# A change to a kernel

A Trainium2 kernel in raw Bass. Each change is traced through the code before it is run; then its result is given, and at the end why.

## The inputs

From the reference program:

~~~python
kernel_name = 'mk_gnn_ffn_d2_gnn_r8_6d3f58'
~~~

The reference program's inputs, by name, type and shape:

~~~text
x: float32 [1250, 512]
src: int32 [41250]
dst: int32 [41250]
edge_attr_512: float32 [41250, 512]
L0_gnn_Wm: float32 [512, 512]
L0_gnn_bm: float32 [512]
L0_gnn_Wu: float32 [512, 1024]
L0_gnn_bu: float32 [512]
L0_gnn_gamma: float32 [512]
L0_gnn_beta: float32 [512]
L0_ffn_router_w: float32 [8, 512]
L0_ffn_w1_all: float32 [8, 256, 512]
L0_ffn_b1_all: float32 [8, 256]
L0_ffn_w2_all: float32 [8, 512, 256]
L0_ffn_b2_all: float32 [8, 512]
L1_gnn_eps: float32 []
L1_gnn_W1: float32 [512, 1024]
L1_gnn_b1: float32 [1024]
L1_gnn_g1: float32 [1024]
L1_gnn_be1: float32 [1024]
L1_gnn_W2: float32 [1024, 512]
L1_gnn_b2: float32 [512]
L1_gnn_g2: float32 [512]
L1_gnn_be2: float32 [512]
L1_ffn_gfc1_w: float32 [512, 512]
L1_ffn_gfc1_b: float32 [512]
L1_ffn_gfc2_w: float32 [8, 512]
L1_ffn_gfc2_b: float32 [8]
L1_ffn_W1: float32 [256, 512]
L1_ffn_b1: float32 [256]
L1_ffn_W2: float32 [512, 256]
L1_ffn_b2: float32 [512]
L1_ffn_ln_g: float32 [512]
L1_ffn_ln_b: float32 [512]
L1_ffn_tv_W1: float32 [8, 256, 512]
L1_ffn_tv_b1: float32 [8, 256]
L1_ffn_tv_W2: float32 [8, 512, 256]
L1_ffn_tv_b2: float32 [8, 512]
L1_ffn_tv_ln_g: float32 [8, 512]
L1_ffn_tv_ln_b: float32 [8, 512]
~~~

## The kernel

This version passes the check below. Parts that the changes do not touch are left out, as marked.

~~~python
from contextlib import ExitStack
import concourse.bass as bass
from concourse import mybir
F32 = mybir.dt.float32
F32R = mybir.dt.float32r
F16 = mybir.dt.float16
BF16 = mybir.dt.bfloat16
I32 = mybir.dt.int32
U32 = mybir.dt.uint32
ALU = mybir.AluOpType
ACT = mybir.ActivationFunctionType
AX = mybir.AxisListType.X
P = 128
NODES, D, EDGES = 1250, 512, 41250
# ... lines 15 to 20 stand in the diff
TABLE = BATCHES + 7
ROWS_IN = BATCHES + SLOTS
NPAD = 1280
SRC_PAD = 1250
QSTEP = 2000
STEPS = 64
VISITS_MAX = (BATCHES * STEPS + 2) // SLOTS
HOT = 32
SIDE = 26
MAIN = 112
TO_INT = 12582912.0
EXPERTS, FF = 8, 256
# ... lines 33 to 41 left out
BANKS = 8
CHUNK = 384
SUB = CHUNK // P
PARTS = -(-NODES // CHUNK)
# ... lines 46 to 57 stand in the diff
                  ("be2", 4), ("gfc1_b", 4)]:
    VEC[_name] = (_at, _at + _n)
    _at += _n
NVEC = _at
def psum_jobs():
# ... lines 63 to 65 left out
    for t in range(TILES + LAG):
        if t < TILES:
            jobs.append(("update", t))
        jobs += [("router", g) for g, (_, at, _) in enumerate(GROUPS) if at == t]
        jobs += [("rank", g) for g, (_, _, at) in enumerate(GROUPS) if at == t]
        jobs += [("index", g) for g, (_, _, at) in enumerate(GROUPS) if at + 1 == t]
# ... lines 72 to 79 left out
    jobs += [("gates",)] + [("rows", r) for r in range(3)] + [("b1m",)]
# ... lines 81 to 100 left out
def gnn_ffn_kernel(nc, a, out, counts, picked_rows, expert_rows):
    job_number = psum_jobs()
    norm_number = norm_calls()
    with ExitStack() as ctx:
        def sb(name, shape, dt=F32):
            return ctx.enter_context(nc.sbuf_tensor(name, shape, dt))
# ... lines 107 to 113 stand in the diff
        late = sb("late", [P, TILES * NPAD])
        U = sb("U", [P, 8 * NODES])
        W = sb("W", [P, 8192])
        rows = sb("rows", [P, 3, D])
        with nc.sbuf_tensor("hi", [P, GROUP, D], F32R) as hi, nc.sbuf_tensor("lo", [P, GROUP, D], F32R) as lo:
            pass
        spare = sb("spare", [P, 2 * GROUP * D])
        ident = sb("ident", [P, P])
        vec = sb("vec", [P, NVEC])
        small = sb("small", [P, 208])
        rng = sb("rng", [2, TABLE + 8], I32)
        AT3 = AT[0:TP, :].rearrange("p (s n) -> p s n", s=TILES)
        ATX = late[0:TP, :].rearrange("p (s n) -> p s n", s=TILES)
        def view(region, at, parts, *shape):
            n = 1
            for s in shape:
                n *= s
            v = region[0:parts, at:at + n]
            if len(shape) == 2:
                return v.rearrange("p (a b) -> p a b", a=shape[0])
            return v
        X = view(XR, 0, TP, TILES, D)
        ZT = view(U, 0, P, KT, NPAD)
        UP = KT * NPAD
        def slot_view(region, at, n, s):
            return region[:, at + s * n:at + (s + 1) * n]
        edge_rows = [XR[:, 0:GROUP * D], XR[:, GROUP * D:2 * GROUP * D], spare[:, 0:GROUP * D]]
        src_hot = [slot_view(spare, 2048, 250, s).bitcast(BF16).rearrange("p (j n) -> p j n", j=GROUP) for s in range(SLOTS)]
        key_hot = [slot_view(spare, 2800, 400, s).bitcast(BF16).rearrange("p (j n) -> p j n", j=GROUP) for s in range(SLOTS)]
# ... lines 143 to 145 left out
        NT = TABLE * GROUP
        idx = W[:, 6144:6144 + 2 * NT].bitcast(I32)
        quot = view(W, 6848, P, NT)
        dst_f = view(U, UP, P, NT)
        src_f = view(U, UP + 352, P, NT)
        key_all = view(U, UP + 704, P, TABLE, 2 * GROUP)
        src_rem = view(U, UP + 1408, P, NT)
# ... lines 153 to 178 left out
        pick_row = view(W, 7396 + 748, TP, PICKS)
# ... lines 180 to 191 left out
        rw = route(680, 2, TILES)
# ... lines 193 to 196 left out
        tri = sb("tri", [TP, TP], BF16)
        ones_b = sb("ones_b", [TP, TP], BF16)
        moe_n = sb("moe_n", [1, EXPERTS + 14], I32)
        iota8 = sb("iota8", [TP, EXPERTS])
        router_w = sb("router_w", [P, KT, EXPERTS])
        UT = view(U, 0, P, 8, NODES)
        eyeps = view(U, UP + 4700, TP, TP)
        w_msg = view(W, 0, P, KT, D)
        joint = [w_msg[:, :, i * P:(i + 1) * P] for i in range(KT)]
        w_upd = view(W, 2048, P, 8, D)
        upd = [view(U, UP + s * D, TP, D) for s in range(2)]
        act_out = [view(U, UP + (2 + s) * D, TP, D) for s in range(2)]
        bias_part = [view(W, 3072 + s * D, TP, D) for s in range(2)]
        moe_w1 = [U[:, UP + 2048:UP + 2048 + W1_COLS], W[:, 4096:4096 + W1_COLS]]
        moe_w2 = [view(W, s * 1024, P, 2, D) for s in range(2)]
        tok = [view(spare, s * SUB * D, P, SUB, D) for s in range(2)]
        HTf = HT[:, :, :].rearrange("p k n -> p (k n)")
        h0T = [view(HTf, t * KT * TP, P, KT, TP) for t in range(TILES)]
        own = [view(U, 7849 + t * D, TP, D) if t < 4 else view(HTf, (t - 4) * D, TP, D) for t in range(TILES)]
        h1T = [view(HTf, 3072 + t % RING * KT * TP, P, KT, TP) for t in range(TILES)]
# ... lines 217 to 223 stand in the diff
        gfc1 = view(late, 8192, P, KT, D)
        ffn_w1 = view(late, 10240, P, KT * FF)
        ffn_w2 = view(late, 11264, P, 2 * D)
        tv_w2 = view(W, 0, P, EXPERTS, 2 * D)
        tv_rows = view(U, UP, EXPERTS + 1, FF + 3 * D)
        gfc2 = view(U, UP + 1800, P, KT, EXPERTS)
        gfc2_b = view(U, UP + 1840, 1, EXPERTS)
        gB9 = view(U, UP + 1900, EXPERTS + 1, 2, TP)
        ghmB = view(U, 4000, P, KT, P)
        ffn_hidden = view(U, 0, P, 2, NODES)
        hi_half, lo_half = (v[:, :, :].rearrange("p a (b d) -> p (a b) d", b=2) for v in (hi, lo))
        psum = [ctx.enter_context(nc.psum_tensor(f"psum{b}", [P, 512], F32)) for b in range(BANKS)]
        ln_st = sb("ln_st", [TP, TILES, 6])
        ln_mv = sb("ln_mv", [TP, TILES, 2])
        ln_rs = sb("ln_rs", [TP, TILES])
        ln_ve = sb("ln_ve", [TP, TILES])
        ln_nb = sb("ln_nb", [TP, TILES])
        bn_scale = sb("bn_scale", [P, 12])
        bn_shift = sb("bn_shift", [P, 12])
        deg_inv = sb("deg_inv", [TP, TILES])
        rng_f = sb("rng_f", [2, TABLE])
        zeros = sb("zeros", [P, D], BF16)
        one_r = sb("one_r", [P, P], F32R)
# ... lines 247 to 269 left out
        idx_in, x_in, vec_in, wmsg_in, wupd_in, rows_in = (sem(n) for n in (
# ... lines 271 to 273 left out
        tables = sem("tables")
        table_T = sem("table_T")
# ... lines 276 to 279 left out
        rows_landed = [sem(f"edge_rows_landed{s}") for s in range(SLOTS)]
        keys_ready = [sem(f"keys_ready{s}") for s in range(SLOTS)]
        hot_ready = [sem(f"hot_ready{s}") for s in range(SLOTS)]
        sums_full = [sem(f"sums_full{s}") for s in range(SLOTS)]
        sums_copied = [sem(f"sums_copied{s}") for s in range(SLOTS)]
        sums_T = [sem(f"sums_T{s}") for s in range(SLOTS)]
        counts_full = [sem(f"counts_full{s}") for s in range(SLOTS)]
        flushed = [sem(f"flushed{s}") for s in range(SLOTS)]
# ... lines 288 to 292 left out
        dummy_set, h1_stored, placed, picked = sem("dummy_set"), sem("h1_stored"), sem("placed"), sem("picked")
# ... lines 294 to 305 left out
        gathered = [sem(f"gathered{t}") for t in range(TILES)]
        cover_ready, cover_full = sem("cover_ready"), sem("cover_full")
        counts_done, counts_safe, counts_stored, counts_restored = (sem(n) for n in (
            "counts_done", "counts_safe", "counts_stored", "counts_restored"))
        converted = {n: sem(f"converted_by_{n}") for n in ("act", "dve", "pool")}
# ... lines 311 to 316 stand in the diff
        logits_in, exp_done, carried = sem("logits_in"), sem("exp_done"), sem("carried")
        xh_done, bias_done = sem("xh_done"), sem("bias_done")
        over_ready = sem("over_ready")
# ... lines 320 to 328 left out
        class Place:
            def __init__(self, eng, with_base=False):
                self.eng = eng
                self.batch, self.step, self.steps, self.more = (
                    eng.alloc_register(n) for n in ("batch", "step", "steps", "more"))
                eng.reg_mov(self.batch, 0)
                eng.reg_mov(self.step, 0)
                self.load()
            def at(self):
                return self.eng.snap(self.batch, min_val=0, max_val=ROWS_IN - 1)
            def load(self):
                self.eng.reg_load(self.steps, rng[0:1, bass.ds(self.at(), 1)])
            def advance(self):
                eng = self.eng
                eng.reg_add(self.step, self.step, 1)
                eng.reg_sub(self.more, self.steps, self.step)
                eng.reg_alu(self.more, self.more, 1, ALU.min)
                eng.reg_mul(self.step, self.step, self.more)
                eng.reg_add(self.batch, self.batch, 1)
                eng.reg_sub(self.batch, self.batch, self.more)
                self.load()
        def rounds(eng):
            eng.wait_ge(rng_ready, 1)
            return eng.value_load(rng[0:1, TABLE:TABLE + 1], min_val=BATCHES // SLOTS, max_val=VISITS_MAX)
# ... lines 353 to 356 left out
        class Chunk:
# ... lines 358 to 364 left out
            def load(self):
                at = self.eng.snap(self.expert, min_val=0, max_val=EXPERTS + 8)
# ... lines 367 to 377 left out
            def advance(self):
                eng = self.eng
                eng.reg_add(self.part, self.part, 1)
                eng.reg_sub(self.more, self.parts, self.part)
                eng.reg_alu(self.more, self.more, 1, ALU.min)
                eng.reg_mul(self.part, self.part, self.more)
                eng.reg_add(self.expert, self.expert, 1)
                eng.reg_sub(self.expert, self.expert, self.more)
                self.load()
        def chunk_rounds(eng):
            eng.wait_ge(chunks_ready, 1)
            return eng.value_load(moe_n[0:1, EXPERTS + 11:EXPERTS + 12], min_val=EXPERTS // 2 - 1, max_val=CHUNKS_MAX // 2 - 1)
# ... lines 390 to 397 left out
        def bank(job):
            return psum[Q(job) % BANKS]
# ... lines 400 to 403 left out
        def half_slot(eng, layer, k):
            n = layer * 2 * TILES + k
            if n >= 2 * GROUP:
                eng.wait_ge(split_used, n - 2 * GROUP + 1)
            return n % (2 * GROUP)
        block = ctx.enter_context(nc.Block())
        @block.sync
        def _(sp):
            def load_rows(s, first):
                sp.dma_start(edge_rows[s], a["edge_attr"][bass.ds(first, GROUP * P), :]
                             .rearrange("(p j) d -> p (j d)", j=GROUP)).then_inc(rows_landed[s], 16)
            sp.dma_start(idx, a["edges"]).then_inc(idx_in, 16)
# ... lines 416 to 428 stand in the diff
                for s in range(SLOTS):
                    if not (isinstance(i, int) and i == 0):
                        sp.wait_ge(sums_full[s], i)
                    if not (isinstance(i, int) and i == 0 and s == 0):
                        load_rows(s, sp.snap(place.at() * (GROUP * P)))
# ... lines 434 to 439 stand in the diff
                    sp.dma_start(router_w[:, :, :], a["router_w"]).then_inc(landed["router_w"], 16)
            with sp.Fori(SIDE, n_rounds) as i:
                one_round(i)
            sp.wait_ge(over_ready, 1)
            over_reg = sp.alloc_register("over")
            sp.reg_load(over_reg, over)
            many = sp.snap(over_reg, min_val=0, max_val=1)
# ... lines 447 to 450 left out
            sp.sem_inc(counts_safe, 1)
            with sp.If(many > 0):
                for s in range(TILES):
# ... lines 454 to 464 stand in the diff
                sp.dma_start(moe_w2[s], a["moe_w2"][bass.ds(e, 1), :, :, :].rearrange("e p k f -> p (e k) f")).then_inc(moe_in[s], 16)
            for t in range(TILES):
                if t == TILES - 1:
# ... lines 468 to 476 stand in the diff
            load_weights(1, ahead.weights())
            ahead.advance()
            with sp.Fori(0, rest) as i:
                for s in range(2):
                    expert = ahead.weights()
                    sp.wait_ge(moe_copied[s], i * 3 + (3 + s))
                    load_weights(s, expert)
                    ahead.advance()
# ... lines 485 to 493 stand in the diff
            full(sp, ("gin", 1, NC3 - 1, 1))
            sp.dma_start(gfc1, a["gfc1"]).then_inc(landed["tv_w1"], 16)
            sp.dma_start(tv_w1, a["tv_w1"]).then_inc(landed["tv_w1"], 16)
# ... lines 497 to 503 left out
            for t in range(TILES):
# ... lines 505 to 508 left out
                sp.dma_start(out[t * TP:t * TP + MAIN, :], X[0:MAIN, t, :]).then_inc(stored, 16)
                sp.dma_start(out[t * TP + MAIN:(t + 1) * TP, :], X[MAIN:TP, t, :]).then_inc(stored, 16)
            sp.wait_ge(stored, 32 * TILES)
        @block.gpsimd
        def _(pl):
            pl.memset(U[:, 0:KT * NPAD], 0.0).then_inc(zeroed, 1)
# ... lines 515 to 517 left out
            pl.affine_select(out=ident[:, :], in_=ident[:, :], compare_op=ALU.not_equal, fill=1.0, base=0,
                             pattern=[[-1, P]], channel_multiplier=1).then_inc(consts, 1)
            pl.iota(step_base, pattern=[[WIN, STEPS]], base=0, channel_multiplier=0,
                    allow_small_or_imprecise_dtypes=True).then_inc(consts, 1)
            pl.iota(iota_src, pattern=[[1, TP]], base=0, channel_multiplier=0,
                    allow_small_or_imprecise_dtypes=True).then_inc(consts, 1)
            pl.iota(iota_key, pattern=[[QSTEP, TILES], [1, WIN]], base=0, channel_multiplier=0,
                    allow_small_or_imprecise_dtypes=True).then_inc(consts, 1)
            pl.iota(iota_dst, pattern=[[1, HOT]], base=0, channel_multiplier=0,
                    allow_small_or_imprecise_dtypes=True).then_inc(consts, 1)
            pl.iota(iota8[:, :], pattern=[[1, EXPERTS]], base=0, channel_multiplier=0,
                    allow_small_or_imprecise_dtypes=True).then_inc(consts, 1)
            pl.memset(tri[:, :], 1.0).then_inc(pool, 1)
            pl.memset(ones_b[:, :], 1.0).then_inc(pool, 1)
            pl.memset(moe_n[:, :], 1).then_inc(pool, 1)
# ... lines 533 to 539 stand in the diff
            pl.wait_ge(vec_in, 32)
            pl.tensor_scalar(eps1, eps_in, 1.0, None, ALU.add).then_inc(pool, 1)
            def inv_std(name, i):
                pl.wait_ge(var_ready, norm_number[name, i] + 1)
# ... lines 544 to 548 left out
            def scale_and_shift(name, t):
                inv_std(name, t)
                pl.wait_ge(inv_std_ready, norm_number[name, t] + 1)
                pl.tensor_scalar(ln_nb[:, t:t + 1], ln_mv[:, t, 0:1], ln_rs[:, t:t + 1], -1.0, ALU.mult, ALU.mult).then_inc(shift_ready, 1)
            for t in range(TILES):
                scale_and_shift("h0", t)
            pl.wait_ge(counts_safe, 1)
            for s in range(TILES):
                if CONVERT[s] == "pool":
# ... lines 558 to 564 stand in the diff
            pl.wait_ge(degrees_known, 1)
            for t in range(TILES + 1):
                if t < TILES:
                    if t >= 2:
                        pl.wait_ge(own_ready, t - 1)
                    pl.tensor_scalar(bias_part[t % 2], joint_b, has_edge[:, t:t + 1], None, ALU.mult).then_inc(bias_parts, 1)
# ... lines 571 to 575 left out
            pl.iota(iota_row, pattern=[[1, P]], base=0, channel_multiplier=0,
                    allow_small_or_imprecise_dtypes=True).then_inc(consts, 1)
            pl.iota(no_row, pattern=[[1, SPARE_COLUMNS]], base=PICK_ROWS, channel_multiplier=0,
# ... lines 579 to 584 left out
            pl.tensor_scalar(eyeps, ident[0:TP, 0:TP], eps1, None, ALU.mult).then_inc(pool, 1)
            def take_list(to, table, chunk, count):
                pl.tensor_copy(to, table[:, bass.ds(chunk.column(), SUB)]).then_inc(listed, 1)
                chunk.advance()
                pl.wait_ge(listed, count)
                pl.sem_inc(passed, 1)
            def gather(s, chunk, count):
                take_list(fetch_list[s], row_index, chunk, count)
                for r in range(SUB):
                    pl.indirect_dma_start(tok[s][:, r, :], None, picked_rows[:, :],
                                          bass.IndirectOffsetOnAxis(ap=fetch_list[s][:, r:r + 1], axis=0)).then_inc(tok_in[s], 16)
# ... lines 596 to 602 stand in the diff
            pl.wait_ge(index_ready, 2)
            def store(s, i, count):
                for r in range(SUB):
# ... lines 606 to 611 left out
                    pl.indirect_dma_start(expert_rows[:, :], bass.IndirectOffsetOnAxis(ap=store_list[s][:, r:r + 1], axis=0),
# ... lines 613 to 622 left out
            for t in range(TILES):
                pl.wait_ge(h2_ready, t + 1)
                pl.tensor_tensor(X[:, t, :], X[:, t, :], H[:, t, :], ALU.add).then_inc(xh_done, 1)
# ... lines 626 to 630 left out
            emptied(pl, ("rows", 0))
            emptied(pl, ("rows", 2))
            for t in range(TILES):
                pl.wait_ge(h3_ready, t + 1)
                emptied(pl, ("h3_T", t))
                pl.tensor_tensor(H[:, t, :], H[:, t, :], rows[0:TP, 0, :], ALU.add).then_inc(bias_done, 1)
                pl.tensor_tensor(X[:, t, :], X[:, t, :], rows[0:TP, 2, :], ALU.add).then_inc(bias_done, 1)
            for t in range(TILES + 1):
                if t < TILES:
                    inv_std("y", t)
                if 1 <= t <= TILES - ADDED_LAST:
                    pl.wait_ge(y_ready, t)
                    pl.tensor_tensor(X[:, t - 1, :], X[:, t - 1, :], H[:, t - 1, :], ALU.add).then_inc(out_ready, 1)
        @block.scalar
        def _(ac):
            ac.wait_ge(dve, 2)
            for at, w, src in ((0, 64, zeros), (64, 1, ones), (65, 63, zeros)):
                nc.scalar.activation(one_r[:, at:at + w], src[:, 0:1].broadcast_to([P, w]), ACT.Copy).then_inc(one_r_set, 1)
            for s in range(TILES):
                nc.scalar.activation(ATX[:, s, :], zeros[0:TP, 0:1].broadcast_to([TP, NPAD]), ACT.Copy).then_inc(zeroed, 1)
# ... lines 651 to 655 left out
            def copy_sums(s, i):
                ac.wait_ge(sums_full[s], i + 1)
                ac.wait_ge(sums_T[s], i + 1)
                nc.scalar.activation(sums[s], psum[s][:, 0:P], ACT.Copy).then_inc(sums_copied[s], 1)
            def split_half(layer, k):
                r, s = divmod(k, TILES)
                at = half_slot(ac, layer, k)
                if layer * 2 * TILES + k >= 2 * GROUP:
                    ac.wait_ge(split_lo, layer * 2 * TILES + k - 2 * GROUP + 1)
                nc.scalar.activation(hi_half[0:TP, at, :], H[:, s, r * 256:(r + 1) * 256], ACT.Copy).then_inc(split_hi, 1)
            n_rounds = rounds(ac)
            for i in range(SIDE):
                for s in range(SLOTS):
# ... lines 669 to 675 left out
                    if v == OWN_AT - 1:
                        ac.wait_ge(side_full, KT + 1)
                        nc.scalar.activation(joint_b, psum[6][0:TP, :], ACT.Copy).then_inc(side_copied, 1)
                    if OWN_AT <= v < OWN_AT + OWN * TILES and (v - OWN_AT) % OWN == OWN - 1:
                        t = (v - OWN_AT) // OWN
                        ac.wait_ge(side_full, KT + 2 + t)
                        nc.scalar.activation(own[t], psum[6][0:TP, :], ACT.Copy).then_inc(side_copied, 1)
# ... lines 683 to 693 left out
            for k in range(2 * GROUP):
                split_half(0, k)
                if k == 1:
                    for s in range(TILES):
                        if CONVERT[s] == "act":
                            to, ex = in_place(s)
                            nc.scalar.activation(to, ex, ACT.Copy).then_inc(converted["act"], 1)
# ... lines 701 to 788 left out
            for t in range(TILES):
                ac.wait_ge(y_scaled, t + 1)
                ac.wait_ge(inv_std_ready, norm_number["y", t] + 1)
                nc.scalar.activation(H[:, t, :], H[:, t, :], ACT.Identity, scale=ln_rs[:, t:t + 1],
                                     bias=no_bias[0:TP, :]).then_inc(y_ready, 1)
        @block.vector
        def _(ve):
            for s in range(SLOTS):
                ve.sem_inc(flushed[s], 1)
            steps = [0]
            def did(ins):
                steps[0] += 1
                ins.then_inc(dve, 1)
            def settle():
                ve.wait_ge(dve, steps[0])
            def chain(ins):
                did(ins)
                settle()
# ... lines 807 to 810 left out
            def normalize(dst, src, name, t):
                ve.wait_ge(inv_std_ready, norm_number[name, t] + 1)
                return nc.vector.tensor_scalar(dst, src, ln_mv[:, t, 0:1], ln_rs[:, t:t + 1], ALU.subtract, ALU.mult)
            did(nc.vector.memset(ones[:, :], 1.0))
            did(nc.vector.memset(zeros[:, :], 0.0))
            did(nc.vector.memset(g9[:, :], 1.0))
            did(nc.vector.memset(no_bias, 0.0))
            did(nc.vector.memset(lnc[:, :], 1.0 - EXPERTS * MERGE))
            settle()
            did(nc.vector.memset(lnc[0:EXPERTS, :], MERGE))
# ... lines 821 to 861 stand in the diff
                nc.vector.tensor_tensor(src_hot[s], iota_src.unsqueeze(1).broadcast_to([P, GROUP, TP]),
                                        src_rem[:, bass.ds(b * GROUP, GROUP)].unsqueeze(2).broadcast_to([P, GROUP, TP]),
                                        ALU.is_equal)
                ve.wait_ge(keys_ready[s], i + 1)
                for j in range(GROUP):
                    nc.vector.tensor_scalar(key_hot[s][:, j, :], iota_key, keys[s][:, j:j + 1], None, ALU.is_equal)
# ... lines 868 to 877 stand in the diff
                ve.wait_ge(counts_full[s], i + 2)
                into = ATX[:, :, bass.ds(at, WIN)]
                nc.vector.tensor_tensor(into, psum[SLOTS + s][0:TP, 0:TILES * WIN].rearrange("p (q w) -> p q w", q=TILES), into, ALU.add)
                ve.wait_ge(sums_T[s], i + 2)
                into = ZT[:, :, bass.ds(at, WIN)]
                nc.vector.tensor_tensor(into, psum[s][:, P:2 * P].rearrange("p (k w) -> p k w", k=KT)[:, :, 0:WIN], into,
# ... lines 884 to 892 stand in the diff
                                           op0=ALU.is_le, op1=ALU.mult).then_inc(cover_ready, 1)
            ve.wait_ge(zeroed, TILES + 1)
# ... lines 895 to 901 stand in the diff
                if i == 1:
                    ve.wait_ge(cover_full, 1)
                    chain(nc.vector.tensor_reduce(depth, psum[7][0:1, 0:BATCHES], AX, ALU.max))
                    chain(nc.vector.tensor_scalar(depth, depth, float(F32R_SAFE // (GROUP * P)), None, ALU.is_gt))
                    nc.vector.tensor_copy(over, depth).then_inc(over_ready, 1)
                if i < TILES:
                    layer_norm_stats(H[:, i, :], i)
            with ve.Fori(SIDE, n_rounds) as i:
                one_round(i)
            for s in range(SLOTS):
                ve.wait_ge(flushed[s], n_rounds + 1)
            ve.sem_inc(counts_done, 1)
            ve.wait_ge(counts_safe, 1)
            def split_half(layer, k):
                r, s = divmod(k, TILES)
                at = half_slot(ve, layer, k)
                ve.wait_ge(split_hi, layer * 2 * TILES + k + 1)
                nc.vector.tensor_tensor(lo_half[0:TP, at, :], H[:, s, r * 256:(r + 1) * 256],
                                        hi_half[0:TP, at, :].bitcast(F32), ALU.subtract).then_inc(split_lo, 1)
            for k in range(TILES + 5):
                if k < TILES and CONVERT[k] == "dve":
                    to, ex = in_place(k)
                    nc.vector.tensor_copy(to, ex).then_inc(converted["dve"], 1)
# ... lines 925 to 963 left out
            def place(g, ts):
# ... lines 965 to 1055 left out
            nc.vector.tensor_scalar(moe_n[:, EXPERTS + 11:EXPERTS + 12], rounds_f, 1.0, None, ALU.subtract).then_inc(chunks_ready, 1)
# ... lines 1057 to 1064 left out
            nc.vector.tensor_tensor(top_v, top_v, per_node(rtmp), ALU.subtract).then_inc(logits_in, 1)
            rest = chunk_rounds(ve)
            def copy_tokens(s, i):
                for f in range(KT):
                    ve.wait_ge(tok_T[s], i * KT + (f + 1))
                    nc.vector.tensor_copy(tokT[s][:, f, :], psum[f][:, 0:CHUNK]).then_inc(tokT_copied[s], 1)
# ... lines 1071 to 1073 left out
            def copy_out(s, i):
                for r in range(SUB):
# ... lines 1076 to 1079 left out
                    nc.vector.tensor_tensor(moe_o[s][:, r, :], psum[6 + b][:, :], moe_b2[s], ALU.add).then_inc(moe_copied[b], 1)
# ... lines 1081 to 1094 left out
            did(nc.vector.tensor_reduce(rsum, top_v, AX, ALU.add))
            chain(nc.vector.tensor_tensor(rtmp, top_v[:, :, 0], top_v[:, :, 1], ALU.add))
            chain(nc.vector.scalar_tensor_tensor(out=rtmp, in0=rsum, scalar=1e-9, in1=rtmp, op0=ALU.mult, op1=ALU.add))
            chain(nc.vector.reciprocal(rtmp, rtmp))
            for k in range(2):
                did(nc.vector.tensor_tensor(rw[:, k, :], top_v[:, :, k], rtmp, ALU.mult))
# ... lines 1101 to 1109 stand in the diff
                    split_half(1, t - 2)
            for k in range(TILES - 1, 2 * TILES):
                split_half(1, k)
            for name, arr, n_out, normed, off, gv, bv in (("up", UT, 8, up_norm, 0, "g1", "be1"),
                                                          ("down", HT, KT, down_norm, 8, "g2", "be2")):
                for h in range(n_out):
                    for q, (c, w) in enumerate(COLS):
                        emptied(ve, (name, h, q))
                        did(nc.vector.bn_stats(ch_stats[:, 6 * q:6 * q + 6], arr[:, h, c:c + w]))
                    settle()
# ... lines 1120 to 1124 left out
                    chain(nc.vector.tensor_tensor(sc, ch_rstd, vec[:, g0:g0 + 1], ALU.mult))
                    chain(nc.vector.tensor_tensor(sh, ch_mv[:, 0:1], sc, ALU.mult))
                    nc.vector.tensor_tensor(sh, vec[:, b0:b0 + 1], sh, ALU.subtract).then_inc(normed, 1)
            for t in range(TILES):
# ... lines 1129 to 1131 left out
                frees(nc.vector.tensor_tensor(X[:, t, :], bank(job)[0:TP, :], X[:, t, :], ALU.add), job)
                emptied(ve, job)
                layer_norm_stats(X[:, t, :], t)
# ... lines 1135 to 1137 left out
            chain(nc.vector.tensor_reduce(ghm, gsum.rearrange("p (o q) -> p o q", o=KT), AX, ALU.add))
            chain(nc.vector.tensor_scalar(ghm, ghm, 1.0 / NODES, None, ALU.mult))
            nc.vector.tensor_copy(ghmB, ghm.unsqueeze(2).broadcast_to([P, KT, P])).then_inc(ghm_ready, 1)
# ... lines 1141 to 1146 left out
            nc.vector.tensor_copy(gB9[:, 0, :], g9[0:EXPERTS + 1, :].broadcast_to([EXPERTS + 1, TP])).then_inc(g_ready, 1)
# ... lines 1148 to 1153 left out
            for w, tv, ready in merges:
                if ready is w2m_ready:
                    ve.wait_ge(landed["tv_w2"], 16)
                for e in range(EXPERTS):
                    ins = nc.vector.scalar_tensor_tensor(out=w, in0=tv[e], scalar=gB[:, e:e + 1], in1=w,
# ... lines 1159 to 1169 left out
            for t in range(TILES):
# ... lines 1171 to 1178 left out
                nc.vector.scalar_tensor_tensor(out=h, in0=h, scalar=ln_mv[:, t, 0:1], in1=rows[0:TP, 1, :],
                                               op0=ALU.subtract, op1=ALU.mult).then_inc(y_scaled, 1)
            for t in range(TILES - ADDED_LAST, TILES):
                ve.wait_ge(y_ready, t + 1)
                nc.vector.tensor_tensor(X[:, t, :], X[:, t, :], H[:, t, :], ALU.add).then_inc(last_ready, 1)
        @block.tensor
        def _(pe):
# ... lines 1186 to 1188 left out
            def take(job, loops=0):
# ... lines 1190 to 1192 left out
                return psum[n % BANKS]
# ... lines 1194 to 1201 left out
            pe.wait_ge(tables, 1)
            nc.tensor.transpose(psum[0][0:TABLE, 0:P], b_min, ident[:, :])
            nc.tensor.transpose(psum[1][0:TABLE, 0:P], b_max, ident[:, :]).then_inc(table_T, 1)
            pe.wait_ge(tables, 2)
            nc.tensor.matmul(psum[2][:, 0:TABLE], base_wide, ident[0:TABLE, 0:TABLE], start=True, stop=True).then_inc(table_T, 1)
            pe.wait_ge(tables, 3)
            nc.tensor.transpose(psum[3][0:2, 0:TABLE], stat, ident[0:TABLE, 0:TABLE]).then_inc(table_T, 1)
            def beside(v):
                if JOINT_AT <= v < ROW_AT:
                    n, k = divmod(v - JOINT_AT, KT)
                    if v == JOINT_AT:
                        pe.wait_ge(wmsg_in, 16)
                        pe.wait_ge(wupd_in, 16)
                    left, right, ends = w_msg[:, k, n * P:(n + 1) * P], w_upd[:, KT + k, :], KT
                elif ROW_AT <= v < OWN_AT:
                    n, k = KT, v - ROW_AT
                    if k == 0:
                        pe.wait_ge(bmB_ready, 1)
                    left, right, ends = bmB[:, k, 0:TP], w_upd[:, KT + k, :], KT
# ... lines 1221 to 1226 stand in the diff
                        left, right, ends = h0T[t][:, k, :], w_upd[:, k, :], OWN
                    else:
                        pe.wait_ge(rows_in, 16)
                        left, right, ends = ones[0:1, 0:TP], rows[0:1, 0, :], OWN
# ... lines 1231 to 1234 left out
                mm = nc.tensor.matmul(psum[6][0:left.shape[-1], :], left, right, start=(k == 0), stop=(k == ends - 1))
                if k == ends - 1:
                    mm.then_inc(side_full, 1)
            def visit(s, i):
# ... lines 1239 to 1241 left out
                for j in range(GROUP):
                    for f in range(KT):
                        mm = nc.tensor.matmul(psum[s][HOT * f:HOT * (f + 1), 0:P], dst_hot[s][:, j, :],
                                              edge_rows[s][:, j * D + f * P:j * D + (f + 1) * P], start=(j == 0),
                                              stop=(j == GROUP - 1), tile_position=(0, HOT * f))
                mm.then_inc(sums_full[s], 1)
                for j in range(GROUP):
                    mm = nc.tensor.matmul(psum[SLOTS + s][0:TP, 0:TILES * WIN], src_hot[s][:, j, :], key_hot[s][:, j, :],
                                          start=(j == 0), stop=(j == GROUP - 1))
                mm.then_inc(counts_full[s], 1)
                if isinstance(i, int):
                    beside(i * SLOTS + s)
                pe.wait_ge(sums_copied[s], i + 1)
                nc.tensor.transpose(psum[s][:, P:2 * P], sums[s], ident[:, :]).then_inc(sums_T[s], 1)
            n_rounds = rounds(pe)
# ... lines 1257 to 1293 left out
            def degrees_turned():
# ... lines 1295 to 1297 left out
                for t in range(TILES):
                    q, at = divmod(t, 4)
# ... lines 1300 to 1561 left out
def kernel(**inputs):
    import numpy as np
    import concourse.bacc as bacc
    from concourse.bass_utils import run_bass_kernel_spmd
    g = {k: np.asarray(v) for k, v in inputs.items()}
    def kxm(w):
        return np.ascontiguousarray(w.reshape(-1, P, w.shape[1]).transpose(1, 0, 2))
    def by_partition(i, fill):
        last = np.broadcast_to(fill, (TABLE * GROUP * P - EDGES,)).astype(np.int32)
        return np.concatenate([i, last]).reshape(TABLE, P, GROUP).transpose(1, 0, 2).reshape(P, -1)
# ... lines 1572 to 1578 stand in the diff
        "rows": np.stack([g["L0_gnn_bu"], g["L0_gnn_gamma"], g["L0_gnn_beta"]]),
        "vec": np.ascontiguousarray(np.concatenate([cols(g[n]) for n in (
            "L0_gnn_bm", "L1_gnn_b1", "L1_gnn_g1", "L1_gnn_be1", "L1_gnn_b2", "L1_gnn_g2",
            "L1_gnn_be2", "L1_ffn_gfc1_b")], axis=1)),
        "eps": g["L1_gnn_eps"].reshape(1, 1),
        "router_w": kxm(g["L0_ffn_router_w"].T),
        "moe_w1": np.stack([np.concatenate([kxm(w.T).reshape(P, -1), cols(b)], axis=1)
                            for w, b in zip(g["L0_ffn_w1_all"], g["L0_ffn_b1_all"])]),
        "moe_w2": np.stack([kxm(w.T) for w in g["L0_ffn_w2_all"]]),
# ... lines 1588 to 1590 left out
        "gfc2_b": g["L1_ffn_gfc2_b"].reshape(1, EXPERTS),
        "ffn_w1": kxm(g["L1_ffn_W1"].T).reshape(P, -1), "ffn_w2": kxm(g["L1_ffn_W2"].T).reshape(P, -1),
        "tv_w1": np.stack([kxm(w.T).reshape(P, -1) for w in g["L1_ffn_tv_W1"]], axis=1),
        "tv_w2": np.stack([kxm(w.T).reshape(P, -1) for w in g["L1_ffn_tv_W2"]], axis=1),
        "tv_rows": np.concatenate([np.concatenate([g["L1_ffn_tv_" + n], g["L1_ffn_" + n][None]]) for n in (
# ... lines 1596 to 1600 left out
    out = nc.dram_tensor("out", (NODES, D), F32, kind="ExternalOutput").ap()
    counts = nc.dram_tensor("counts", (TP, TILES * NPAD), F32, kind="Internal").ap()
    picked_rows = nc.dram_tensor("picked_rows", (PICK_ROWS, D), F32, kind="Internal").ap()
    expert_rows = nc.dram_tensor("expert_rows", (PICK_ROWS + SPARE_COLUMNS, D), F32, kind="Internal").ap()
    gnn_ffn_kernel(nc, aps, out, counts, picked_rows, expert_rows)
    r = run_bass_kernel_spmd(nc, [{f"in_{n}": v for n, v in f.items()}], core_ids=[0])
    return r.results[0]["out"]
~~~

## The check

Each version is built for the chip and then run in the instruction-level simulator with its race detector on. The run must end, and the outputs must be finite and agree with the reference within bounds. A version can fail by a data race, a semaphore race, a deadlock, NaN or inf, wrong values, a read of memory that it has not written, or a refusal by the build. The simulator fills memory that was never written with NaN and refuses most reads of bytes that still belong to an earlier tile. The race detector takes semaphore waits and drains, with what follows from them, as order. Queue order serves between TensorE's matmuls and transposes, except in the row-tile case below; on another engine it does not order a compute instruction's write after an earlier compute instruction's read, whatever the distance. It also counts as data races, when nothing orders them, two engines on one PSUM bank and 32-partition quadrant, reads included; two matmuls from different row tiles of one tiling mode into one bank and quadrant; and two Pool instructions in which different Q7 cores both read or both write the same 16 partitions, the cores being counted from each operand's start partition. A wait on an engine's compute instruction covers its earlier compute instructions. Most reads of SBUF or PSUM bytes last written under another tensor's name are refused, padding included.

## Change 1, to the kernel above

~~~diff
--- before.py
+++ after.py
@@ -15,6 +15,7 @@
 TILES, TP = 10, 125
 KT = D // P
 GROUP = 4
+X_LOADS = 3
 SLOTS = 3
 WIN = 20
 BATCHES = -(-EDGES // (GROUP * P))
@@ -46,12 +47,12 @@
 COLUMNS = EXPERTS * PARTS * SUB
 SPARE_COLUMNS = COLUMNS + PARTS * SUB
 PICKS = 2 * TILES
-PICK_ROWS = TP * (1 + PICKS)
+PICK_ROWS = P * (1 + PICKS)
 CHUNKS_MAX = EXPERTS + (2 * NODES - EXPERTS) // CHUNK
 W1_COLS = KT * FF + 2
 GROUPS = [(range(0, 3), 5, 6), (range(3, 6), 8, 9), (range(6, 9), 11, 12), (range(9, 10), 12, 12)]
 LAG, RING = 2, 3
-JOINT_AT, ROW_AT, OWN_AT, OWN = 3, 3 + KT * KT, 3 + KT * KT + KT, KT + 1
+JOINT_AT, ROW_AT, OWN_AT, OWN = 6, 6 + KT * KT, 6 + KT * KT + KT, KT + 1
 VEC = {}
 _at = 0
 for _name, _n in [("bm", 4), ("b1", 8), ("g1", 8), ("be1", 8), ("b2", 4), ("g2", 4),
@@ -107,7 +108,8 @@
         def sem(name):
             return ctx.enter_context(nc.semaphore(name))
         XR = sb("X", [P, TILES * D])
-        H = sb("H", [TP, TILES, D])
+        HR = sb("H", [P, TILES, D])
+        H = HR[0:TP, :, :]
         HT = sb("HT", [P, KT, NODES])
         with nc.sbuf_tensor("AT", [P, TILES * NPAD], F32R) as AT:
             pass
@@ -217,7 +219,7 @@
         tokT = [view(HTf, s * KT * CHUNK, P, KT, CHUNK) for s in range(2)]
         hidden = [view(U, s * 2 * CHUNK, P, 2, CHUNK) for s in range(2)]
         moe_o = [view(U, 1536 + s * SUB * D, P, SUB, D) for s in range(2)]
-        back = [view(U, t * 2 * D, TP, 2, D) if t < TILES - 1 else view(HTf, 0, TP, 2, D) for t in range(TILES)]
+        back = [view(U, t * 2 * D, P, 2, D) if t < TILES - 1 else view(HTf, 0, P, 2, D) for t in range(TILES)]
         w1 = view(W, 4096, P, KT, HID)
         w2 = view(W, 0, P, 8, D)
         tv_w1 = view(late, 0, P, EXPERTS, KT * FF)
@@ -311,6 +313,7 @@
         var_ready, inv_std_ready = sem("var_ready"), sem("inv_std_ready")
         bmB_ready = sem("bmB_ready")
         gelu_done, beta_added = sem("gelu_done"), sem("beta_added")
+        pads_set = sem("pads_set")
         degrees_known, bias_parts, own_ready = sem("degrees_known"), sem("bias_parts"), sem("own_ready")
         side_full, side_copied = sem("side_full"), sem("side_copied")
         h1_ready, pair_b1_set = sem("h1_ready"), sem("pair_b1_set")
@@ -416,13 +419,11 @@
             load_rows(0, 0)
             sp.dma_start(vec[:, :], a["vec"]).then_inc(vec_in, 16)
             sp.dma_start(eps_in, a["eps"].broadcast_to([TP, 1])).then_inc(vec_in, 16)
-            x_rows = a["x"].rearrange("(t p) d -> p t d", p=TP)
             def load_x(to):
-                sp.dma_start(to[0:MAIN, :, :], x_rows[0:MAIN, :, :]).then_inc(x_in, 16)
-                sp.dma_start(to[MAIN:TP, :, :], x_rows[MAIN:TP, :, :]).then_inc(x_in, 16)
-            load_x(H)
+                for t in range(0, TILES, GROUP):
+                    sp.dma_start(to[:, t:min(t + GROUP, TILES), :], a["x"][:, t:min(t + GROUP, TILES), :]).then_inc(x_in, 16)
+            load_x(HR)
             sp.dma_start(w_msg, a["w_msg"]).then_inc(wmsg_in, 16)
-            sp.dma_start(w_upd, a["w_upd"]).then_inc(wupd_in, 16)
             n_rounds = rounds(sp)
             place = Place(sp)
             def one_round(i):
@@ -434,6 +435,10 @@
                     place.advance()
             for i in range(SIDE):
                 one_round(i)
+                if i == 0:
+                    sp.dma_start(w_upd[:, KT:2 * KT, :], a["w_upd"][:, KT:2 * KT, :]).then_inc(wupd_in, 16)
+                if i == 2:
+                    sp.dma_start(w_upd[:, 0:KT, :], a["w_upd"][:, 0:KT, :]).then_inc(wupd_in, 16)
                 if i == 3:
                     sp.dma_start(rows[:, :, :], a["rows"].unsqueeze(0).broadcast_to([P, 3, D])).then_inc(rows_in, 16)
                 if i == 6:
@@ -454,11 +459,13 @@
                     wait_converted(sp, s)
                 sp.dma_start(late[0:TP, :], counts).then_inc(counts_restored, 16)
                 sp.wait_ge(counts_restored, 16)
-            load_x(X)
-            sp.dma_start(picked_rows[0:TP, :].rearrange("p (h d) -> p h d", h=2), zeros[0:TP, :].bitcast(F32).unsqueeze(1)
-                         .broadcast_to([TP, 2, D // 2])).then_inc(dummy_set, 16)
+            load_x(XR[:, :].rearrange("p (t d) -> p t d", t=TILES))
+            sp.dma_start(picked_rows[0:P, :].rearrange("p (h d) -> p h d", h=2), zeros[:, :].bitcast(F32).unsqueeze(1)
+                         .broadcast_to([P, 2, D // 2])).then_inc(dummy_set, 16)
+            sp.dma_start(expert_rows[P:PICK_ROWS, :].rearrange("(m p) d -> m p d", p=P)[:, TP:P, :].rearrange("m p (h d) -> m (p h) d", h=2),
+                         zeros[0:PICKS, :].bitcast(F32).unsqueeze(1).broadcast_to([PICKS, 2 * (P - TP), D // 2])).then_inc(pads_set, 16)
             def by_pick(rows):
-                return rows[TP:PICK_ROWS, :].rearrange("(k t p) d -> t p k d", k=2, t=TILES)
+                return rows[P:PICK_ROWS, :].rearrange("(k t p) d -> t p k d", k=2, t=TILES)
             def load_weights(s, e):
                 sp.dma_start(moe_w1[s], a["moe_w1"][bass.ds(e, 1), :, :].rearrange("e p n -> p (e n)")).then_inc(moe_in[s], 16)
                 sp.dma_start(moe_b2[s], a["moe_b2"][bass.ds(e, 1), :].broadcast_to([P, D])).then_inc(moe_in[s], 16)
@@ -468,9 +475,7 @@
                     emptied(sp, ("update", TILES - 1))
                     load_weights(0, 0)
                 sp.wait_ge(h1_ready, t + 1)
-                for at, to in ((0, MAIN), (MAIN, TP)):
-                    sp.dma_start(by_pick(picked_rows)[t, at:to, :, :], H[at:to, t, :].unsqueeze(1).broadcast_to([to - at, 2, D]))\
-                      .then_inc(h1_stored, 16)
+                sp.dma_start(by_pick(picked_rows)[t], HR[:, t, :].unsqueeze(1).broadcast_to([P, 2, D])).then_inc(h1_stored, 16)
             rest = chunk_rounds(sp)
             ahead = Chunk(sp, "ahead")
             ahead.advance()
@@ -485,9 +490,9 @@
             for s in range(2):
                 sp.wait_ge(moe_stored[s], rest * (16 * SUB) + 16 * SUB)
             sp.wait_ge(moe_drained, 1)
+            sp.wait_ge(pads_set, 16)
             for t in range(TILES):
-                for at, to in ((0, MAIN), (MAIN, TP)):
-                    sp.dma_start(back[t][at:to, :, :], by_pick(expert_rows)[t, at:to, :, :]).then_inc(gathered[t], 16)
+                sp.dma_start(back[t], by_pick(expert_rows)[t]).then_inc(gathered[t], 16)
             sp.wait_ge(h2_ready, TILES)
             sp.dma_start(w1, a["w1"]).then_inc(landed["w1"], 16)
             sp.dma_start(w2, a["w2"]).then_inc(landed["w2"], 16)
@@ -533,7 +538,7 @@
             pl.wait_ge(pool, 5)
             pl.affine_select(out=tri[:, :], in_=tri[:, :], compare_op=ALU.is_gt, fill=0.0, base=0,
                              pattern=[[1, TP]], channel_multiplier=-1).then_inc(consts, 1)
-            pl.iota(pick_row, pattern=[[TP, PICKS]], base=TP, channel_multiplier=1,
+            pl.iota(pick_row, pattern=[[P, PICKS]], base=P, channel_multiplier=1,
                     allow_small_or_imprecise_dtypes=True).then_inc(consts, 1)
             pl.iota(chunk_steps, pattern=[[CHUNK, 4]], base=0, channel_multiplier=0,
                     allow_small_or_imprecise_dtypes=True).then_inc(consts, 1)
@@ -558,7 +563,7 @@
                     to, ex = in_place(s)
                     pl.tensor_copy(to, ex).then_inc(converted["pool"], 1)
             pl.wait_ge(rows_in, 16)
-            pl.wait_ge(x_in, 64)
+            pl.wait_ge(x_in, 32 * X_LOADS)
             for t in range(TILES):
                 pl.tensor_tensor(X[:, t, :], X[:, t, :], rows[0:TP, 2, :], ALU.add).then_inc(beta_added, 1)
             pl.wait_ge(side_copied, KT + 1 + TILES)
@@ -596,7 +601,7 @@
             rest = chunk_rounds(pl)
             ahead, done = Chunk(pl, "ahead"), Chunk(pl, "done")
             pl.wait_ge(dummy_set, 16)
-            pl.wait_ge(h1_stored, 32 * TILES)
+            pl.wait_ge(h1_stored, 16 * TILES)
             pl.wait_ge(index_ready, 1)
             gather(0, ahead, 1)
             gather(1, ahead, 2)
@@ -821,41 +826,39 @@
             def by_batch(v):
                 return v.rearrange("p (b j) -> p b j", j=GROUP)
             ve.wait_ge(idx_in, 16)
-            did(nc.vector.tensor_copy(dst_f, idx[:, 0:NT]))
-            chain(nc.vector.tensor_copy(src_f, idx[:, NT:2 * NT]))
+            chain(nc.vector.tensor_copy(dst_f, idx[:, 0:NT]))
             did(nc.vector.tensor_reduce(b_min, by_batch(dst_f), AX, ALU.min))
             nc.vector.tensor_reduce(b_max, by_batch(dst_f), AX, ALU.max).then_inc(tables, 1)
-            chain(nc.vector.tensor_scalar(quot, src_f, 1.0 / TP, 0.5 / TP - 0.5, ALU.mult, ALU.add))
-            chain(nc.vector.tensor_scalar(quot, quot, TO_INT, TO_INT, ALU.add, ALU.subtract))
-            did(nc.vector.scalar_tensor_tensor(out=src_rem, in0=quot, scalar=-float(TP), in1=src_f,
-                                               op0=ALU.mult, op1=ALU.add))
-            did(nc.vector.tensor_scalar(key_all[:, :, 0:GROUP], by_batch(quot), float(QSTEP), None, ALU.mult))
+            did(nc.vector.tensor_copy(src_f, idx[:, NT:2 * NT]))
             low, high, span = stat[:, 1:2], small[0:TABLE, 73:74], small[0:TABLE, 14:15]
             ve.wait_ge(table_T, 1)
             chain(nc.vector.tensor_reduce(low, psum[0][0:TABLE, 0:P], AX, ALU.min))
-            chain(nc.vector.tensor_reduce(high, psum[1][0:TABLE, 0:P], AX, ALU.max))
+            did(nc.vector.tensor_reduce(high, psum[1][0:TABLE, 0:P], AX, ALU.max))
             nc.vector.tensor_copy(base_wide, low.broadcast_to([TABLE, P])).then_inc(tables, 1)
+            settle()
             chain(nc.vector.tensor_tensor(span, high, low, ALU.subtract))
             ve.wait_ge(consts, 6)
             chain(nc.vector.tensor_scalar(above, step_base[0:TABLE, :], span, None, ALU.is_le))
+            ve.wait_ge(tables, 2)
             nc.vector.tensor_reduce(stat[:, 0:1], above, AX, ALU.add).then_inc(tables, 1)
-            ve.wait_ge(table_T, 2)
-            chain(nc.vector.tensor_tensor(key_all[:, :, GROUP:2 * GROUP], by_batch(dst_f),
-                                          psum[2][:, 0:TABLE].unsqueeze(2).broadcast_to([P, TABLE, GROUP]), ALU.subtract))
-            did(nc.vector.tensor_tensor(key_all[:, :, 0:GROUP], key_all[:, :, 0:GROUP], key_all[:, :, GROUP:2 * GROUP], ALU.add))
+            chain(nc.vector.tensor_scalar(quot, src_f, 1.0 / TP, 0.5 / TP - 0.5, ALU.mult, ALU.add))
+            chain(nc.vector.tensor_scalar(quot, quot, TO_INT, TO_INT, ALU.add, ALU.subtract))
             ve.wait_ge(table_T, 3)
             did(nc.vector.tensor_copy(rng[:, 0:TABLE], psum[3][0:2, 0:TABLE]))
             chain(nc.vector.tensor_reduce(visits_f, psum[3][0:1, 0:BATCHES], AX, ALU.add))
             chain(nc.vector.tensor_scalar(visits_f, visits_f, 1.0 / SLOTS, 1.0 / SLOTS, ALU.mult, ALU.add))
             chain(nc.vector.tensor_scalar(visits_f, visits_f, TO_INT, TO_INT, ALU.add, ALU.subtract))
             nc.vector.tensor_copy(rng[0:1, TABLE:TABLE + 1], visits_f).then_inc(rng_ready, 1)
-            n_rounds = rounds(ve)
-            place = Place(ve)
+            did(nc.vector.scalar_tensor_tensor(out=src_rem, in0=quot, scalar=-float(TP), in1=src_f,
+                                               op0=ALU.mult, op1=ALU.add))
+            did(nc.vector.tensor_scalar(key_all[:, :, 0:GROUP], by_batch(quot), float(QSTEP), None, ALU.mult))
+            chain(nc.vector.tensor_tensor(key_all[:, :, GROUP:2 * GROUP], by_batch(dst_f),
+                                          psum[2][:, 0:TABLE].unsqueeze(2).broadcast_to([P, TABLE, GROUP]), ALU.subtract))
+            chain(nc.vector.tensor_tensor(key_all[:, :, 0:GROUP], key_all[:, :, 0:GROUP], key_all[:, :, GROUP:2 * GROUP], ALU.add))
             low_reg = ve.alloc_register("window_low")
             window = [ve.alloc_register(f"window{s}") for s in range(SLOTS)]
-            def hots(s, i):
-                b = place.at()
-                step = ve.snap(place.step, min_val=0, max_val=STEPS - 1)
+            def hots(s, i, place=None):
+                b, step = (place.at(), ve.snap(place.step, min_val=0, max_val=STEPS - 1)) if place else (0, 0)
                 ve.wait_ge(counts_full[s], i + 1)
                 nc.vector.tensor_scalar(keys[s], key_all[:, bass.ds(b, 1), :].rearrange("p b j -> p (b j)"),
                                         step_base[:, bass.ds(step, 1)], None, ALU.subtract).then_inc(keys_ready[s], 1)
@@ -868,10 +871,11 @@
                 nc.vector.tensor_tensor(dst_hot[s], iota_dst.unsqueeze(1).broadcast_to([P, GROUP, HOT]),
                                         keys[s][:, GROUP:2 * GROUP].unsqueeze(2).broadcast_to([P, GROUP, HOT]),
                                         ALU.is_equal).then_inc(hot_ready[s], 1)
-                ve.reg_load(low_reg, rng[1:2, bass.ds(b, 1)])
-                ve.reg_mul(window[s], place.step, WIN)
-                ve.reg_add(window[s], window[s], low_reg)
-                place.advance()
+                if place:
+                    ve.reg_load(low_reg, rng[1:2, bass.ds(b, 1)])
+                    ve.reg_mul(window[s], place.step, WIN)
+                    ve.reg_add(window[s], window[s], low_reg)
+                    place.advance()
             def flush(s, i):
                 at = ve.snap(window[s], min_val=0, max_val=NODES - 1)
                 ve.wait_ge(flushed[s - 1], i + 1 + (s > 0))
@@ -884,9 +888,13 @@
                                         ALU.add).then_inc(flushed[s], 1)
             def one_round(i):
                 for s in range(SLOTS):
-                    hots((s + 1) % SLOTS, i if s < SLOTS - 1 else i + 1)
+                    hots((s + 1) % SLOTS, i if s < SLOTS - 1 else i + 1, place)
                     flush(s, i)
             hots(0, 0)
+            n_rounds = rounds(ve)
+            ve.reg_load(window[0], rng[1:2, 0:1])
+            place = Place(ve)
+            place.advance()
             lows = psum[2][0:BATCHES, 0:BATCHES]
             chain(nc.vector.tensor_scalar(starts_after, lows, stat[0:BATCHES, 1:2], None, ALU.is_ge))
             nc.vector.scalar_tensor_tensor(out=covers, in0=lows, scalar=high[0:BATCHES, :], in1=starts_after,
@@ -895,7 +903,7 @@
             for i in range(SIDE):
                 one_round(i)
                 if i == 0:
-                    ve.wait_ge(x_in, 32)
+                    ve.wait_ge(x_in, 16 * X_LOADS)
                     ve.wait_ge(vec_in, 32)
                     bm = vec[:, VEC["bm"][0]:VEC["bm"][1]]
                     nc.vector.tensor_copy(bmB, bm.unsqueeze(2).broadcast_to([P, KT, P])).then_inc(bmB_ready, 1)
@@ -1101,9 +1109,9 @@
             settle()
             for t in range(TILES + 1):
                 if t < TILES:
-                    ve.wait_ge(gathered[t], 32)
+                    ve.wait_ge(gathered[t], 16)
                     for k in range(2):
-                        chain(nc.vector.scalar_tensor_tensor(out=X[:, t, :], in0=back[t][:, k, :], scalar=rw[:, k, t:t + 1], in1=X[:, t, :],
+                        chain(nc.vector.scalar_tensor_tensor(out=X[:, t, :], in0=back[t][0:TP, k, :], scalar=rw[:, k, t:t + 1], in1=X[:, t, :],
                                                              op0=ALU.mult, op1=ALU.add))
                     layer_norm_stats(X[:, t, :], t)
                 if t >= 2:
@@ -1221,6 +1229,8 @@
                 elif OWN_AT <= v < OWN_AT + OWN * TILES:
                     t, k = divmod(v - OWN_AT, OWN)
                     n = KT + 1 + t
+                    if v == OWN_AT:
+                        pe.wait_ge(wupd_in, 32)
                     if k == 0:
                         pe.wait_ge(h0_copied, t + 1)
                     if k < KT:
@@ -1572,7 +1582,7 @@
     def cols(v):
         return v.reshape(-1, P).T
     f = {
-        "x": g["x"],
+        "x": np.pad(g["x"].reshape(TILES, TP, D).transpose(1, 0, 2), ((0, P - TP), (0, 0), (0, 0))),
         "edges": np.ascontiguousarray(np.concatenate([by_partition(g["dst"], g["dst"][-1]), by_partition(g["src"], SRC_PAD)], axis=1)),
         "edge_attr": np.concatenate([g["edge_attr_512"], np.zeros((ROWS_IN * GROUP * P - EDGES, D), np.float32)]),
         "w_msg": kxm(g["L0_gnn_Wm"]), "w_upd": kxm(g["L0_gnn_Wu"].T),
~~~

### Trace

1. Hunks in order.
- Constants: `X_LOADS = 3`, `PICK_ROWS` from 125\*21 to 128\*21 = 2688, `JOINT_AT` from 3 to 6 with `ROW_AT` 22 and `OWN_AT` 26.
- `HR` is a 128-partition tensor, and `H` is its first 125 rows. `back` goes to 128 partitions. New semaphore `pads_set`.
- SP: `load_x` is three DMAs. `w_upd` becomes two DMAs on `wupd_in`, after rounds 0 and 2. A pad fill of `expert_rows` is added, and each `h1_stored` and `gathered` transfer is one DMA.
- Pool: `pick_row` stride, waits on `x_in` 96 and `h1_stored` 160.
- DVE: the table prologue is reordered, and `hots(0, 0)` moves ahead of `rounds`. Waits on `x_in` 48 and `gathered` 16.
- PE: an added wait `wupd_in` 32 at `OWN_AT`. Host: `x` is padded to [128, 10, 512].

2. Counts for `x`. The loop `range(0, TILES, GROUP)` gives t = 0, 4, 8, so three DMAs and 48. DVE waits `16 * X_LOADS` = 48 for the `HR` load. The `XR` load is issued after round SIDE-1, long after DVE's wait in round 0, because SP's later rounds need `sums_full` from hots made after that wait. Pool waits 32\*3 = 96. These balance, and the two batches are separated.

3. Are the pad rows of `HR` written before `picked_rows` reads them? `load_x(HR)` writes all 128 partitions under the name `H`, and DVE waited for that. `HR[:, t, :]` broadcast to [128, 2, 512] matches `by_pick(picked_rows)[t]` with rows 128 + (k\*10 + t)\*128 + p. The iota `pattern=[[P, PICKS]], base=P` gives the same row numbers for p < 125.

4. Are the pad rows of `expert_rows` written before `back` reads them? Rows 128..2687 split into 20 blocks of 128, and `[:, TP:P, :]` is three rows of 512, seen as [20, 6, 256]. The source is `zeros[0:20]` as 256 fp32, broadcast to [20, 6, 256]. The scatter names only rows p < 125 or rows from `PICK_ROWS` on, so the bytes differ. `sp.wait_ge(pads_set, 16)` stands before the reads.

5. `back[t]` now writes partitions 125..127 too. Tiles 0..8 cover U[0:9216] and tile 9 covers HTf[0:1024]. The tenants `hidden`, `moe_o` and `moe_w1` already used 125 of those partitions, and the same `moe_stored` and `moe_drained` waits precede the loads. DVE reads `back[t][0:TP, k, :]` after `gathered[t]` 16, which is one DMA. No new overlap shows.

6. DVE prologue: `dst_f` is chained before the reductions. `src_f` is issued with `did` and settled by the chain on `low`. `high` is issued with `did`, and `settle()` precedes `span`. `base_wide` reads the chained `low`. `ve.wait_ge(tables, 2)` precedes the write of `stat[:, 0:1]`. `quot` is settled by its two chains, `src_rem` and `key_all` follow, and the last add is chained, so `hots(0, 0)` reads finished data. Some neighbouring views (`above`, `b_min`) are in omitted lines.

7. PSUM bank 2: the subtraction reads psum[2] after `table_T` 3, which covers the matmul of increment 2. Can PE overwrite the bank before `lows` is read? `visit(2, 0)` follows `hot_ready[2]`, if the omitted start of `visit` waits for it; DVE issues that increment in `one_round(0)`, after `covers`. DVE completion of that later instruction covers the earlier reads.

8. The first window: `hots(0, 0)` uses b = 0, step = 0 and skips the registers. After `rounds(ve)` has waited `rng_ready`, `window[0]` is loaded with low[0], which equals 0\*WIN + low. `place.advance()` then moves to the second visit. `hots(1, 0, place)` carries on from there, so the sequence is the old one.

9. The side schedule: joint at visits 6..21, row at 22..25, own at 26..75. `SIDE * SLOTS` = 78, so all fit. `bmB` is ready from round 0.

10. `w_upd`: the first DMA, half KT:2KT, goes out after SP's round 0, the second after round 2. PE has `if v == JOINT_AT: ... pe.wait_ge(wupd_in, 16)`, now at v = 6. Can the second DMA be in flight while that wait is pending? SP's round 2 does `sp.wait_ge(sums_full[s], 2)` for s = 0, 1, 2. `sums_full[2]` reaches 2 in visit(2, 1), that is v = 5.

11. Following PE: v = 6 is visit(0, 2). Its matmuls raise `sums_full[0]` to 3 and only then comes `beside(6)` with the wait for 16. SP needs only 2, so it may issue the second DMA before PE reaches that wait. Does SP wait for the first DMA anywhere between? Rounds 1 and 2 show only `sums_full` waits and row loads. `rows_landed` concerns the edge rows, and nothing else printed waits on `wupd_in` before v = 6.

12. So two transfers of 16 increments each can be in flight on `wupd_in` against a wait for 16. The Trainium skill's DMA page states that a DMA's increments come from up to 16 engines finishing independently, and that two in-flight DMAs sharing a semaphore can let a wait pass before the first has fully landed. It also says one queue does not order completions. The wait can thus be met by a mix, such as 15 from the first and 1 from the second, with `w_upd[:, KT + k, :]` partly unwritten.

13. Would the old start have closed it? At v = 3 the wait would precede visit(1, 1), and round 2's need of `sums_full[1]` >= 2 would have put the second issue after it. With `JOINT_AT` = 6 that order needs `sums_full[1]` >= 3, which SP asks for only in round 3. The gap is there.

14. The later wait, 32 at v = 26, takes the full total and is sound. Other shared semaphores in the diff (`x_in`, `h1_stored`) are waited at the full sum of what can be in flight.

15. Weighing: the `wupd_in` wait of 16 is not ordered with the second DMA's increments on any schedule. In simulated time the first load has two rounds to land, so values may well be right; the fault is in the ordering. The expected first failure is a semaphore race on `wupd_in`; the remaining doubt is whether the detector accepts two same-queue DMAs as ordered increments.

Verdict before the run: it fails with a semaphore race (chance of passing: 30 in 100).

### Result

The version passed the check.

## Why change 1 passed

A near version produced NaN or inf:

~~~text
NonfiniteError: expert_rows has 3072 nan elements, 2.34375%
~~~

From that version to this one:

~~~diff
--- before.py
+++ after.py
@@ -314,4 +314,5 @@
         bmB_ready = sem("bmB_ready")
         gelu_done, beta_added = sem("gelu_done"), sem("beta_added")
+        pads_set = sem("pads_set")
         degrees_known, bias_parts, own_ready = sem("degrees_known"), sem("bias_parts"), sem("own_ready")
         side_full, side_copied = sem("side_full"), sem("side_copied")
@@ -462,4 +463,6 @@
             sp.dma_start(picked_rows[0:P, :].rearrange("p (h d) -> p h d", h=2), zeros[:, :].bitcast(F32).unsqueeze(1)
                          .broadcast_to([P, 2, D // 2])).then_inc(dummy_set, 16)
+            sp.dma_start(expert_rows[P:PICK_ROWS, :].rearrange("(m p) d -> m p d", p=P)[:, TP:P, :].rearrange("m p (h d) -> m (p h) d", h=2),
+                         zeros[0:PICKS, :].bitcast(F32).unsqueeze(1).broadcast_to([PICKS, 2 * (P - TP), D // 2])).then_inc(pads_set, 16)
             def by_pick(rows):
                 return rows[P:PICK_ROWS, :].rearrange("(k t p) d -> t p k d", k=2, t=TILES)
@@ -488,4 +491,5 @@
                 sp.wait_ge(moe_stored[s], rest * (16 * SUB) + 16 * SUB)
             sp.wait_ge(moe_drained, 1)
+            sp.wait_ge(pads_set, 16)
             for t in range(TILES):
                 sp.dma_start(back[t], by_pick(expert_rows)[t]).then_inc(gathered[t], 16)
~~~

Tiles are now moved whole, so `back[t]` loads all 128 rows of each pick block, while the indirect stores name only real picks (p < 125) or spare rows from `PICK_ROWS` on. Rows 125 to 127 of each block have no other printed writer.

The near version lacked the fill. Its message counts 3072 NaN, 2.34375%. That is 3 rows x 2 picks x 512 columns out of 128 x 2 x 512 = 131072, exactly one `back[t]` load. DVE uses only `back[t][0:TP, k, :]`, so the check objected to the read itself.

Here the DMA into `expert_rows[P:PICK_ROWS, :]...[:, TP:P, :]` writes 20 x 3 rows from `zeros`, and `sp.wait_ge(pads_set, 16)` orders it before the gathers. The fill without the wait was not run. The deciding rule, that never-written memory holds NaN and that a DMA loading it as float32 is refused, comes from the check and the message.

The `wupd_in` wait for 16 was accepted. Likely the checker credits a wait on a later SP row load with covering the earlier `w_upd` load: round 1's `sums_full` follows those row loads, and SP waits for it before issuing the second half.

The trace in hindsight. Steps 11, 12 and 15 went wrong as a forecast of the check. Step 11 dismissed the row loads with "`rows_landed` concerns the edge rows". It did not ask what their completion implies for the earlier `w_upd` load on the same queue.

The printed order is: the first `w_upd` half after round 0, round 1's `load_rows`, PE's visits that consume those rows and raise `sums_full`, then SP's round 2 waits for 2. If queue completion counts as order, the first half has landed before the second is issued. The wait in `visit` is in omitted lines, but the matmuls read `edge_rows[s]`.

Step 12 states the page's rule correctly; that both halves can be in flight at once was the unchecked assumption. Step 15's "not ordered with the second DMA's increments on any schedule" holds for PE's wait, but it did not decide the check: what counts is whether the first half's increments are ordered before the second half is issued. The passing version still has that pattern. Step 4 closed the pad rows correctly, yet step 15 gave them no weight. Step 5 misdescribed the tenants: `hidden`, `moe_o` and `moe_w1` span all 128 partitions, and it was the old `back` that spanned 125.

To carry over. When transfers are widened from 125 to 128 rows, find for every padded DRAM row a writer and a wait before the first read, even if no compute uses it. When two DMAs share a semaphore with a partial wait, judge the checker's order and the chip's separately.
